# A change to a kernel

A Trainium2 kernel in raw Bass. Each change is traced through the code before it is run; then its result is given, and at the end why.

## The inputs

From the reference program:

~~~python
kernel_name = 'mk_adj_resnorm_d1_adj_r2_c4870f'
_drawn_inputs = setup_inputs
def setup_inputs(seed: int=0):
    np.random.seed(seed)
    _w = jnp.asarray
    def _rec_inputs():
        import jax
        import jax.numpy as jnp
        _gk = jax.random.key(seed)
        x = -0.001547 + 1.001 * jax.random.normal(jax.random.fold_in(_gk, 1), (1354, 64), jnp.float32)
        _w = (1.0 + jnp.arange(1354, dtype=jnp.float32)) ** (-0.5)
        _w = _w / _w.mean()
        _pij = jnp.clip(0.0118168 * _w[:, None] * _w[None, :], 0.0, 1.0)
        _a = jax.random.uniform(jax.random.fold_in(_gk, 2), (1354, 1354)) < _pij
        _a = jnp.logical_or(_a, jnp.eye(1354, dtype=bool))
        _af = _a.astype(jnp.float32)
        _af = _af * jax.random.uniform(jax.random.fold_in(_gk, 3), (1354, 1354), jnp.float32, 0.05, 1)
        adj = _af
        return (x, adj)
    x, adj = _rec_inputs()
    def _L0_gnn_setup():
        import jax, jax.numpy as jnp
        import numpy as np
        def _laplacian(A):
            d = jnp.sum(A, axis=-1)
            dinv = 1.0 / jnp.sqrt(d)
            return A * dinv[:, None] * dinv[None, :]
        def _poly(A, theta):
            t = jax.nn.sigmoid(theta)
            N = A.shape[-1]
            P = jnp.eye(N, dtype=A.dtype)
            seg = P
            for i in range(theta.shape[0]):
                seg = seg @ A
                P = P + seg * t[i]
            return P
        key = jax.random.key(seed)
        k1, k2, k3, k4 = jax.random.split(key, 4)
        N, DIN, DOUT, K_CHEB = (2048, 64, 64, 2)
        return {'x': jax.random.normal(k1, (N, DIN), dtype=jnp.float32), 'A': jax.random.uniform(k2, (N, N), dtype=jnp.float32), 'theta': jax.random.normal(k3, (K_CHEB,), dtype=jnp.float32), 'W': jax.random.normal(k4, (DOUT, DIN), dtype=jnp.float32) / np.float32(np.sqrt(DIN)), 'b': jnp.zeros((DOUT,), dtype=jnp.float32), 'k': 4}
    _L0_gnn_all = _L0_gnn_setup()
    _L0_gnn_in = {k: v for k, v in _L0_gnn_all.items() if k in ('theta', 'W', 'b')}
    del _L0_gnn_all
    return {'x': x, 'adj': adj, 'L0_gnn_theta': _L0_gnn_in['theta'], 'L0_gnn_W': _L0_gnn_in['W'], 'L0_gnn_b': _L0_gnn_in['b']}
def setup_inputs(seed=0):
    import zlib
    import numpy as np
    out = dict(_drawn_inputs(seed))
    spreads = {'L0_gnn_b': (0.0, 0.1)}
    factors = {'L0_gnn_theta': 64.0}
    for name, (base, spread) in spreads.items():
        noise = np.random.default_rng([zlib.crc32(name.encode()), seed]).standard_normal(out[name].shape)
        drawn = base * np.exp(spread * noise) if base else spread * noise
        out[name] = jnp.asarray(drawn.astype(out[name].dtype))
    for name, factor in factors.items():
        out[name] = (out[name] * factor).astype(out[name].dtype)
    return out
~~~

## The kernel

This version passes the check below.

~~~python
import concourse.bass as bass
from concourse import mybir
from concourse.alu_op_type import AluOpType as ALU
from contextlib import ExitStack
def build_poly_top4_gnn(nc, x, x_t, adj, theta, w_t, b, out):
    fp32, fp16, bf16, u32 = mybir.dt.float32, mybir.dt.float16, mybir.dt.bfloat16, mybir.dt.uint32
    ACT = mybir.ActivationFunctionType
    N, C = x.shape
    P = 128
    T = -(-N // P)
    LAST = N - (T - 1) * P
    K1 = P - LAST
    K2 = 2 * LAST - K1
    BX, BL = T + 1, T - 1
    NX = BX * P
    PITCH = (T - 1) * P + 16 * -(-LAST // 16)
    BANK = 512
    CHUNKS = [(c, min(c + BANK, N)) for c in range(0, N, BANK)]
    S = 2.0 ** 15
    TOPK = 4
    NT = 2
    LAST_CHUNKS = [(0, 2 * BANK, N), (0, 0, BANK), (0, BANK, 2 * BANK - P), (1, 2 * BANK - P, 2 * BANK)]
    HI_BY_VECTOR = [0, 2, 5, 8]
    SLOTS = 3
    EPS = 1e-5
    rows = lambda t: P if t < T - 1 else LAST
    ctx = ExitStack()
    with ctx:
        sb = lambda name, shape, dt: ctx.enter_context(nc.sbuf_tensor(name, shape, dt))
        sem = lambda name: ctx.enter_context(nc.semaphore(name))
        A = sb("A", [P, T, N], fp32)
        RX = sb("RX", [P, T, NX], fp16)
        RL = sb("RL", [P, T, N], fp16)
        RT = sb("RT", [P, BX + BL, PITCH], fp16)
        prod = sb("prod", [P, SLOTS, N], fp32)
        row_a = sb("row_a", [P, N], fp32)
        row_b = sb("row_b", [P, N], fp32)
        ident = sb("ident", [P, P], fp16)
        dS = sb("dS", [P, T], fp32)
        rdS = sb("rdS", [P, T], fp32)
        c0 = sb("c0", [P, T], fp32)
        Dp = sb("Dp", [P, 32], fp32)
        Up = sb("Up", [P, 32], fp32)
        Fp = sb("Fp", [P, 32], fp32)
        col_t = sb("col_t", [P, 32], fp32)
        uraw = sb("uraw", [P, T], fp32)
        wraw = sb("wraw", [P, T], fp32)
        rD = sb("rD", [P, T], fp32)
        d2 = sb("d2", [P, T], fp32)
        E = sb("E", [P, T], fp32)
        G = sb("G", [P, T], fp32)
        th = sb("th", [P, 2], fp32)
        t01 = sb("t01", [P, 2], fp32)
        t0s = sb("t0s", [P, 1], fp32)
        t1s = sb("t1s", [P, 1], fp32)
        eps = sb("eps", [P, 1], fp32)
        b_row = sb("b_row", [P, C], fp32)
        top = sb("top", [P, 8], fp32)
        tops = sb("tops", [P, 4, 8], fp32)
        idx = sb("idx", [P, 2, 8], u32)
        wgt = sb("wgt", [P, 2, TOPK], fp32)
        stats = sb("stats", [P, 6], fp32)
        mv = sb("mv", [P, 2, 2], fp32)
        std = sb("std", [P, 2], fp32)
        rstd = sb("rstd", [P, 1], fp32)
        xt_sb = prod[0:C, 0, :]
        y_sb = prod[:, 1, 0:T * C]
        wt_sb = prod[0:C, 2, 0:C]
        z = row_b[:, 0:2 * TOPK * C].rearrange("p (s k c) -> p s k c", s=2, k=TOPK)
        xres = row_b[:, 512:512 + T * C].rearrange("p (t c) -> p t c", t=T)
        o = row_b[:, 512 + T * C:512 + T * C + 2 * C].rearrange("p (s c) -> p s c", s=2)
        acc = ctx.enter_context(nc.psum_tensor("acc", [P, 2, 3 * BANK], fp32))
        tp = ctx.enter_context(nc.psum_tensor("tp", [P, 2, 8 * P], fp16))
        y_dram = nc.dram_tensor("y_scratch", (N, C), fp32, kind="Internal").ap()
        col_dram = [nc.dram_tensor(f"col_scratch{n}", (T * P,), fp32, kind="Internal").ap() for n in range(3)]
        adj_landed = [sem(f"adj_landed{t}") for t in range(T)]
        small_landed = sem("small_landed")
        theta_landed = sem("theta_landed")
        b_landed = sem("b_landed")
        xres_landed = sem("xres_landed")
        cleared = sem("cleared")
        ident0 = sem("ident0")
        ident_ready = sem("ident_ready")
        cols_set = sem("cols_set")
        sums_ready = sem("sums_ready")
        rd_ready = sem("rd_ready")
        hi_ready = sem("hi_ready")
        lo_ready = sem("lo_ready")
        t_ready = sem("t_ready")
        t0_ready = sem("t0_ready")
        y_acc = sem("y_acc")
        y_copied = sem("y_copied")
        y_stored = sem("y_stored")
        tp_ready = sem("tp_ready")
        tp_copied = sem("tp_copied")
        rt_landed = [sem(f"rt_landed{t}") for t in range(NT, T)]
        rt_ready = sem("rt_ready")
        mixed_ready = sem("mixed_ready")
        dup_landed = sem("dup_landed")
        hi_own = sem("hi_own")
        uraw_done = sem("uraw_done")
        spare_sqrt = sem("spare_sqrt")
        acc_ready = sem("acc_ready")
        last_chunk = sem("last_chunk")
        prod_ready = sem("prod_ready")
        slot_free = sem("slot_free")
        D_ready = sem("D_ready")
        E_ready = sem("E_ready")
        rd2_ready = sem("rd2_ready")
        colt_ready = sem("colt_ready")
        col_stored = [sem(f"col_stored{n}") for n in range(3)]
        row_landed = [sem(f"row_landed{n}") for n in range(3)]
        row_free = sem("row_free")
        picks_ready = sem("picks_ready")
        z_landed = [sem(f"z_landed{n}") for n in range(2)]
        z_used = sem("z_used")
        mv_ready = sem("mv_ready")
        std_ready = sem("std_ready")
        o_ready = sem("o_ready")
        o_stored = [sem(f"o_stored{n}") for n in range(2)]
        dve_done = sem("dve_done")
        block = ctx.enter_context(nc.Block())
        @block.sync
        def _(sp):
            for t in range(T):
                sp.dma_start(A[0:rows(t), t, :], adj[t * P:t * P + rows(t), :]).then_inc(adj_landed[t], 16)
                if t == 1:
                    sp.dma_start(xt_sb, x_t[:, :]).then_inc(small_landed, 16)
                    sp.dma_start(wt_sb, w_t[:, :]).then_inc(small_landed, 16)
            sp.dma_start(th[:, :], theta.partition_broadcast(P)).then_inc(theta_landed, 16)
            sp.dma_start(b_row[:, :], b.partition_broadcast(P)).then_inc(b_landed, 16)
            def transpose_by_dma(i):
                n = P if i < T - 1 else PITCH - (T - 1) * P
                sp.wait_ge(mixed_ready, i + 1)
                if i == T - 1:
                    sp.wait_ge(dup_landed, 32)
                sp.dma_start_transpose(RT[:, 0:BX, i * P:i * P + n], RX[0:n, i, :]).then_inc(rt_landed[i - NT], 16)
                sp.dma_start_transpose(RT[:, BX:BX + BL, i * P:i * P + n],
                                       RL[0:n, i, 0:BL * P]).then_inc(rt_landed[i - NT], 16)
            def to_every_partition(n, row):
                sp.wait_ge(colt_ready, n + 1)
                for q in range(4):
                    dst = col_dram[n].rearrange("(t q c) -> q t c", q=4, c=32)[q]
                    sp.dma_start(dst, col_t[32 * q:32 * q + T, :]).then_inc(col_stored[n], 16)
                sp.wait_ge(col_stored[n], 64)
                if n == 2:
                    sp.wait_ge(row_free, T)
                sp.dma_start(row[:, :], col_dram[n][0:N].partition_broadcast(P)).then_inc(row_landed[n], 16)
            def transposed(tiles):
                for i in tiles:
                    sp.wait_ge(rt_landed[i - NT], 32)
                    sp.sem_inc(rt_ready, 1)
            transpose_by_dma(2)
            transpose_by_dma(3)
            to_every_partition(0, row_a)
            sp.wait_ge(lo_ready, T)
            sp.dma_start(RX[LAST:P, T - 1, 0:N], RX[0:K1, T - 1, 0:N]).then_inc(dup_landed, 16)
            sp.dma_start(RL[LAST:K2, T - 1, :], RX[K1:LAST, T - 1, 0:N]).then_inc(dup_landed, 16)
            for i in range(4, 7):
                transpose_by_dma(i)
            transposed(range(NT, 7))
            to_every_partition(1, row_b)
            for i in range(7, T):
                transpose_by_dma(i)
            transposed(range(7, T))
            to_every_partition(2, row_a)
            sp.dma_start(xres[:, 0:T - 1, :], x[0:(T - 1) * P, :].rearrange("(t p) c -> p t c", p=P)).then_inc(xres_landed, 16)
            sp.dma_start(xres[0:LAST, T - 1, :], x[(T - 1) * P:N, :]).then_inc(xres_landed, 16)
            for i in range(T):
                sp.wait_ge(o_ready, i + 1)
                sp.dma_start(out[i * P:i * P + rows(i), :], o[0:rows(i), i % 2, :]).then_inc(o_stored[i % 2], 16)
            sp.wait_ge(o_stored[0], 16 * (T - T // 2))
            sp.wait_ge(o_stored[1], 16 * (T // 2))
        @block.gpsimd
        def _(pool):
            nc.gpsimd.memset(ident[:, :], 0.0).then_inc(ident0, 1)
            pool.wait_ge(ident0, 1)
            nc.gpsimd.affine_select(out=ident[:, :], in_=ident[:, :], compare_op=ALU.not_equal, fill=1.0,
                                    base=0, pattern=[[-1, P]], channel_multiplier=1).then_inc(ident_ready, 1)
            nc.gpsimd.memset(RX[:, :, N:NX], 0.0).then_inc(cleared, 1)
            pool.wait_ge(cleared, 1)
            for t in range(T):
                m, c = rows(t), N - LAST
                pool.wait_ge(lo_ready, t + 1)
                nc.gpsimd.tensor_copy(RX[0:m, t, N:N + K1], RL[0:m, t, c:c + K1])
                nc.gpsimd.tensor_copy(RX[0:m, t, N + K1:N + P], RX[0:m, t, c:N])
                nc.gpsimd.tensor_copy(RX[0:m, t, N + P:N + P + LAST - K1], RL[0:m, t, c + K1:N]).then_inc(mixed_ready, 1)
            pool.wait_ge(y_stored, 32)
            for i in range(T):
                m = rows(i)
                pool.wait_ge(picks_ready, i + 1)
                if i >= 2:
                    pool.wait_ge(z_used, i - 1)
                for k in range(TOPK):
                    pool.indirect_dma_start(z[0:m, i % 2, k, :], None, y_dram[:, :],
                                            bass.IndirectOffsetOnAxis(ap=idx[0:m, i % 2, k:k + 1], axis=0)
                                            ).then_inc(z_landed[i % 2], 16)
        @block.scalar
        def _(act):
            def row_sum(t):
                m = rows(t)
                act.wait_ge(adj_landed[t], 16)
                nc.scalar.activation(RX[0:m, t, 0:N], A[0:m, t, :], ACT.Copy, scale=1.0 / S,
                                     accum_out=dS[0:m, t:t + 1]).then_inc(sums_ready, 1)
            def hi_part(t):
                if t in HI_BY_VECTOR:
                    return
                m = rows(t)
                act.wait_ge(rd_ready, t + 1)
                nc.scalar.activation(RX[0:m, t, 0:N], A[0:m, t, :], ACT.Copy,
                                     scale=rdS[0:m, t:t + 1]).then_inc(hi_ready, 1)
            act.wait_ge(cols_set, 1)
            row_sum(0)
            for t in range(1, T):
                row_sum(t)
                hi_part(t - 1)
                if t == 3:
                    act.wait_ge(y_acc, 1)
                    nc.scalar.activation(y_sb[:, 0:(T - 1) * C], acc[:, 1, 0:(T - 1) * C], ACT.Copy).then_inc(y_copied, 1)
                    nc.scalar.activation(y_sb[0:LAST, (T - 1) * C:T * C], acc[0:LAST, 1, (T - 1) * C:T * C],
                                         ACT.Copy).then_inc(y_copied, 1)
                    act.wait_ge(y_copied, 2)
                    act.dma_start(y_dram[0:(T - 1) * P, :].rearrange("(t p) c -> p t c", p=P),
                                  y_sb[:, 0:(T - 1) * C].rearrange("p (t c) -> p t c", c=C)).then_inc(y_stored, 16)
                    act.dma_start(y_dram[(T - 1) * P:N, :],
                                  y_sb[0:LAST, (T - 1) * C:T * C]).then_inc(y_stored, 16)
            act.wait_ge(cols_set, 2)
            act.wait_ge(rd_ready, T)
            nc.scalar.activation(Dp[:, 0:T], rdS[:, :], ACT.Sqrt, scale=1.0 / S).then_inc(D_ready, 1)
            hi_part(T - 1)
            act.wait_ge(theta_landed, 16)
            nc.scalar.activation(t01[:, :], th[:, :], ACT.Sigmoid).then_inc(t_ready, 1)
            nc.scalar.activation(std[:, 0:1], eps[:, :], ACT.Sqrt).then_inc(spare_sqrt, 1)
            def take_product(i):
                g, s, m = i % 2, i % SLOTS, rows(i)
                act.wait_ge(acc_ready, i + 1)
                if i < SLOTS:
                    act.wait_ge(y_stored, 32)
                else:
                    act.wait_ge(slot_free, i - SLOTS + 1)
                nc.scalar.activation(prod[0:m, s, :], acc[0:m, g, 0:N], ACT.Copy,
                                     scale=t1s[0:m, :]).then_inc(prod_ready, 1)
            def take_std(i):
                m = rows(i)
                act.wait_ge(mv_ready, i + 1)
                nc.scalar.activation(std[0:m, i % 2:i % 2 + 1], mv[0:m, i % 2, 1:2], ACT.Sqrt,
                                     bias=eps[0:m, :]).then_inc(std_ready, 1)
            act.wait_ge(t0_ready, 1)
            for i in range(SLOTS):
                take_product(i)
            act.wait_ge(rd2_ready, 1)
            nc.scalar.activation(E[:, :], d2[:, :], ACT.Sqrt).then_inc(E_ready, 1)
            act.wait_ge(spare_sqrt, 1)
            take_product(3)
            take_std(0)
            take_product(4)
            take_std(1)
            for i in range(5, T - 1):
                take_std(i - 3)
                take_product(i)
            take_std(T - 4)
            act.wait_ge(slot_free, T - SLOTS)
            for c, (g, a, z_) in enumerate(LAST_CHUNKS):
                act.wait_ge(last_chunk, c + 1)
                nc.scalar.activation(prod[0:LAST, (T - 1) % SLOTS, a:z_], acc[0:LAST, g, a:z_],
                                     ACT.Copy, scale=t1s[0:LAST, :]).then_inc(prod_ready, 1)
                if c < 2:
                    take_std(T - 3 + c)
            take_std(T - 1)
        @block.vector
        def _(dve):
            count = [0]
            def then(ins):
                count[0] += 1
                ins.then_inc(dve_done, 1)
                dve.wait_ge(dve_done, count[0])
            nc.vector.memset(dS[:, :], 1.0)
            nc.vector.memset(uraw[:, :], 1.0)
            nc.vector.memset(wraw[:, :], 1.0)
            nc.vector.memset(rdS[:, :], 1.0).then_inc(cols_set, 1)
            nc.vector.memset(eps[:, :], EPS)
            nc.vector.memset(Up[:, :], 0.0)
            nc.vector.memset(Fp[:, :], 0.0)
            nc.vector.memset(Dp[:, :], 0.0).then_inc(cols_set, 1)
            dve.wait_ge(cols_set, 2)
            def reciprocal_sum(t):
                m = rows(t)
                dve.wait_ge(sums_ready, t + 1)
                nc.vector.reciprocal(rdS[0:m, t:t + 1], dS[0:m, t:t + 1]).then_inc(rd_ready, 1)
            def lo_part(t):
                m = rows(t)
                if t in HI_BY_VECTOR:
                    dve.wait_ge(rd_ready, t + 1)
                    nc.vector.tensor_scalar(RX[0:m, t, 0:N], A[0:m, t, :], rdS[0:m, t:t + 1], None,
                                            ALU.mult).then_inc(hi_own, 1)
                    dve.wait_ge(hi_own, HI_BY_VECTOR.index(t) + 1)
                else:
                    dve.wait_ge(hi_ready, len([u for u in range(t + 1) if u not in HI_BY_VECTOR]))
                nc.vector.scalar_tensor_tensor(out=RL[0:m, t, :], in0=A[0:m, t, :], scalar=rdS[0:m, t:t + 1],
                                               in1=RX[0:m, t, 0:N], op0=ALU.mult, op1=ALU.subtract
                                               ).then_inc(lo_ready, 1)
            fills = [(b0, min(b0 + 8, BX + BL)) for b0 in range(0, BX + BL, 8)]
            EMPTY_AFTER = [1, 3]
            reciprocal_sum(0)
            for t in range(T):
                if t + 1 < T:
                    reciprocal_sum(t + 1)
                lo_part(t)
                if t in EMPTY_AFTER:
                    i = EMPTY_AFTER.index(t)
                    for n, (b0, b1) in enumerate(fills):
                        f = len(fills) * i + n
                        dve.wait_ge(tp_ready, f + 1)
                        nc.vector.tensor_copy(RT[:, b0:b1, i * P:(i + 1) * P],
                                              tp[:, f % 2, 0:(b1 - b0) * P].rearrange("p (b c) -> p b c", c=P)
                                              ).then_inc(tp_copied, 1)
                if t == T - 2:
                    dve.wait_ge(D_ready, 1)
                    nc.vector.transpose(col_t[:, :], Dp[:, :]).then_inc(colt_ready, 1)
            dve.wait_ge(t_ready, 1)
            nc.vector.tensor_scalar(t1s[:, :], t01[:, 1:2], 1.0 / (S * S), None, ALU.mult).then_inc(t0_ready, 1)
            then(nc.vector.tensor_scalar(t0s[:, :], t01[:, 0:1], 1.0 / S, None, ALU.mult))
            nc.vector.tensor_scalar(c0[:, :], rdS[:, :], t0s[:, :], None, ALU.mult)
            nc.vector.reciprocal(rD[:, :], Dp[:, 0:T])
            def times_row(sums, row, spare, done):
                halves = spare[:, :].bitcast(bf16).rearrange("p (h c) -> p h c", h=2)
                for t in range(T):
                    m = rows(t)
                    if t >= 2:
                        dve.wait_ge(done, t - 1)
                    nc.vector.scalar_tensor_tensor(out=halves[0:m, t % 2, :], in0=A[0:m, t, :], scalar=1.0,
                                                   in1=row[0:m, :], op0=ALU.mult, op1=ALU.mult,
                                                   accum_out=sums[0:m, t:t + 1]).then_inc(done, 1)
                dve.wait_ge(done, T)
            dve.wait_ge(row_landed[0], 16)
            times_row(uraw, row_a, row_b, uraw_done)
            then(nc.vector.scalar_tensor_tensor(out=Up[:, 0:T], in0=uraw[:, :], scalar=1.0 / S, in1=rdS[:, :],
                                                op0=ALU.mult, op1=ALU.mult))
            dve.wait_ge(col_stored[0], 64)
            nc.vector.transpose(col_t[:, :], Up[:, :]).then_inc(colt_ready, 1)
            dve.wait_ge(row_landed[1], 16)
            times_row(wraw, row_b, row_a, row_free)
            then(nc.vector.scalar_tensor_tensor(out=wraw[:, :], in0=wraw[:, :], scalar=1.0 / S, in1=rdS[:, :],
                                                op0=ALU.mult, op1=ALU.mult))
            then(nc.vector.tensor_scalar(wraw[:, :], wraw[:, :], t01[:, 1:2], None, ALU.mult))
            then(nc.vector.scalar_tensor_tensor(out=d2[:, :], in0=Up[:, 0:T], scalar=t01[:, 0:1], in1=wraw[:, :],
                                                op0=ALU.mult, op1=ALU.add))
            then(nc.vector.tensor_tensor(d2[:, :], d2[:, :], rD[:, :], ALU.mult))
            then(nc.vector.tensor_scalar(d2[:, :], d2[:, :], 1.0, None, ALU.add))
            nc.vector.reciprocal(d2[:, :], d2[:, :]).then_inc(rd2_ready, 1)
            dve.wait_ge(E_ready, 1)
            then(nc.vector.tensor_tensor(Fp[:, 0:T], E[:, :], Dp[:, 0:T], ALU.mult))
            dve.wait_ge(col_stored[1], 64)
            nc.vector.transpose(col_t[:, :], Fp[:, :]).then_inc(colt_ready, 1)
            nc.vector.tensor_tensor(G[:, :], E[:, :], rD[:, :], ALU.mult)
            def add_first_order(i, a, z_):
                m, s = rows(i), i % SLOTS
                then(nc.vector.scalar_tensor_tensor(out=prod[0:m, s, a:z_], in0=A[0:m, i, a:z_],
                                                    scalar=c0[0:m, i:i + 1], in1=prod[0:m, s, a:z_],
                                                    op0=ALU.mult, op1=ALU.add))
                if a <= i * P < z_:
                    then(nc.vector.tensor_tensor(prod[0:m, s, i * P:i * P + m], prod[0:m, s, i * P:i * P + m],
                                                 ident[0:m, 0:m], ALU.add))
            def scale_columns(i, a, z_):
                m, s = rows(i), i % SLOTS
                then(nc.vector.tensor_tensor(prod[0:m, s, a:z_], prod[0:m, s, a:z_], row_a[0:m, a:z_], ALU.mult))
            def pick(i):
                m, s = rows(i), i % SLOTS
                if i >= 2:
                    dve.wait_ge(z_landed[i % 2], 64 * (i // 2))
                nc.vector.max_index(idx[0:m, i % 2, :], top[0:m, :], prod[0:m, s, :]).then_inc(slot_free, 1)
                nc.vector.tensor_scalar(wgt[0:m, i % 2, :], top[0:m, 0:TOPK], G[0:m, i:i + 1], None,
                                        ALU.mult).then_inc(picks_ready, 1)
            def combine(i):
                m, s = rows(i), i % 2
                dve.wait_ge(z_landed[s], 64 * (i // 2 + 1))
                dve.wait_ge(picks_ready, i + 1)
                if i >= 2:
                    dve.wait_ge(o_stored[s], 16 * (i // 2))
                src = xres[0:m, i, :]
                for k in range(TOPK):
                    ins = nc.vector.scalar_tensor_tensor(out=o[0:m, s, :], in0=z[0:m, s, k, :],
                                                         scalar=wgt[0:m, s, k:k + 1], in1=src,
                                                         op0=ALU.mult, op1=ALU.add)
                    if k == TOPK - 1:
                        ins.then_inc(z_used, 1)
                        dve.wait_ge(z_used, i + 1)
                    else:
                        then(ins)
                    src = o[0:m, s, :]
                then(nc.vector.bn_stats(stats[0:m, :], o[0:m, s, :]))
                nc.vector.bn_aggr(mv[0:m, s, :], stats[0:m, :]).then_inc(mv_ready, 1)
            def normalise(i):
                m, s = rows(i), i % 2
                dve.wait_ge(std_ready, i + 1)
                then(nc.vector.reciprocal(rstd[0:m, :], std[0:m, s:s + 1]))
                nc.vector.tensor_scalar(o[0:m, s, :], o[0:m, s, :], mv[0:m, s, 0:1], rstd[0:m, :],
                                        ALU.subtract, ALU.mult).then_inc(o_ready, 1)
            for i in range(T - 1):
                dve.wait_ge(prod_ready, i + 1)
                add_first_order(i, 0, N)
                if i == 0:
                    dve.wait_ge(row_landed[2], 16)
                scale_columns(i, 0, N)
                then(nc.vector.max(top[0:P, :], prod[:, i % SLOTS, :]))
                pick(i)
                if i == 0:
                    dve.wait_ge(xres_landed, 32)
                    dve.wait_ge(b_landed, 16)
                    nc.vector.tensor_tensor(xres[:, 0:T - 1, :], xres[:, 0:T - 1, :],
                                            b_row[:, :].unsqueeze(1).to_broadcast([P, T - 1, C]), ALU.add)
                    then(nc.vector.tensor_tensor(xres[0:LAST, T - 1, :], xres[0:LAST, T - 1, :],
                                                 b_row[0:LAST, :], ALU.add))
                if i >= 2:
                    normalise(i - 2)
                if i >= 1:
                    combine(i - 1)
            for c, (_, a, z_) in enumerate(LAST_CHUNKS):
                dve.wait_ge(prod_ready, T + c)
                add_first_order(T - 1, a, z_)
                scale_columns(T - 1, a, z_)
                then(nc.vector.max(tops[0:LAST, c, :], prod[0:LAST, (T - 1) % SLOTS, a:z_]))
                if c == 0:
                    normalise(T - 3)
                    combine(T - 2)
                if c == 1:
                    normalise(T - 2)
            then(nc.vector.max(top[0:LAST, :], tops[0:LAST, :, :]))
            pick(T - 1)
            combine(T - 1)
            normalise(T - 1)
        @block.tensor
        def _(pe):
            pe.wait_ge(small_landed, 32)
            for t in range(T):
                m = rows(t)
                last = nc.tensor.matmul(acc[0:m, 1, t * C:(t + 1) * C], xt_sb[:, t * P:t * P + m], wt_sb,
                                        start=True, stop=True)
            last.then_inc(y_acc, 1)
            pe.wait_ge(ident_ready, 1)
            def transpose_rows(t):
                pe.wait_ge(lo_ready, t + 1)
                for n, b0 in enumerate(range(0, BX + BL, 8)):
                    f = 3 * t + n
                    if n == 1:
                        pe.wait_ge(mixed_ready, t + 1)
                    if f >= 2:
                        pe.wait_ge(tp_copied, f - 1)
                    for j in range(b0, min(b0 + 8, BX + BL)):
                        src = RX[:, t, j * P:(j + 1) * P] if j < BX else RL[:, t, (j - BX) * P:(j - BX + 1) * P]
                        last = nc.tensor.transpose(tp[:, f % 2, (j - b0) * P:(j - b0 + 1) * P], src, ident[:, :])
                    last.then_inc(tp_ready, 1)
            def products(place, i, m, k, chunks=CHUNKS):
                if k < T - 1:
                    terms = [(P, k, RX), (P, k, RL), (P, BX + k, RX)]
                else:
                    terms = [(P, T - 1, RX), (K2, T, RL)]
                for n, (rows_k, block_k, moving) in enumerate(terms):
                    for a, z_ in chunks:
                        last = nc.tensor.matmul(acc[0:m, place, a:z_], RT[0:rows_k, block_k, bass.ds(i * P, m)],
                                                moving[0:rows_k, k, a:z_],
                                                start=k == 0 and n == 0, stop=k == T - 1 and n == len(terms) - 1)
                return last
            transpose_rows(0)
            pe.wait_ge(tp_copied, 3)
            products(0, 0, P, 0)
            pe.wait_ge(lo_ready, 2)
            products(0, 0, P, 1)
            transpose_rows(1)
            pe.wait_ge(tp_copied, 6)
            pe.wait_ge(y_copied, 2)
            products(1, 1, P, 0)
            products(1, 1, P, 1)
            for k in range(2, T):
                pe.wait_ge(lo_ready, k + 1)
                if k == T - 1:
                    pe.wait_ge(dup_landed, 32)
                last0 = products(0, 0, P, k)
                last1 = products(1, 1, P, k)
            last0.then_inc(acc_ready, 1)
            last1.then_inc(acc_ready, 1)
            with pe.Fori(2, T - 2, 2) as i:
                for h in range(2):
                    pe.wait_ge(prod_ready, i + (h - 1))
                    pe.wait_ge(rt_ready, i + (h - 1))
                    for k in range(T):
                        last = products(h, i + h, P, k)
                    last.then_inc(acc_ready, 1)
            pe.wait_ge(rt_ready, T - NT)
            for c, (g, a, z_) in enumerate(LAST_CHUNKS):
                pe.wait_ge(prod_ready, T - 2 + g)
                for k in range(T):
                    last = products(g, T - 1, LAST, k, [(a, z_)])
                last.then_inc(last_chunk, 1)
    return nc
def kernel(x, adj, L0_gnn_theta, L0_gnn_W, L0_gnn_b):
    import numpy as np
    import concourse.bacc as bacc
    from concourse.bass_utils import run_bass_kernel_spmd
    nc = bacc.Bacc("TRN2", target_bir_lowering=False, num_devices=1)
    x, adj, w = np.asarray(x), np.asarray(adj), np.asarray(L0_gnn_W)
    arrays = {
        "x_dram": np.ascontiguousarray(x),
        "xt_dram": np.ascontiguousarray(x.T),
        "adj_dram": np.ascontiguousarray(adj),
        "theta_dram": np.ascontiguousarray(L0_gnn_theta),
        "wt_dram": np.ascontiguousarray(w.T),
        "b_dram": np.ascontiguousarray(L0_gnn_b),
    }
    args = [nc.dram_tensor(n, a.shape, mybir.dt.from_np(a.dtype), kind="ExternalInput").ap() for n, a in arrays.items()]
    out = nc.dram_tensor("out_dram", x.shape, mybir.dt.from_np(x.dtype), kind="ExternalOutput").ap()
    build_poly_top4_gnn(nc, *args, out)
    return run_bass_kernel_spmd(nc, [arrays], core_ids=[0]).results[0]["out_dram"]
~~~

## The check

Each version is built for the chip and then run in the instruction-level simulator with its race detector on. The run must end, and the outputs must be finite and agree with the reference within bounds. A version can fail by a data race, a semaphore race, a deadlock, NaN or inf, wrong values, a read of memory that it has not written, or a refusal by the build. The simulator fills memory that was never written with NaN and refuses most reads of bytes that still belong to an earlier tile. The race detector takes semaphore waits and drains, with what follows from them, as order. Queue order serves between TensorE's matmuls and transposes, except in the row-tile case below; on another engine it does not order a compute instruction's write after an earlier compute instruction's read, whatever the distance. It also counts as data races, when nothing orders them, two engines on one PSUM bank and 32-partition quadrant, reads included; two matmuls from different row tiles of one tiling mode into one bank and quadrant; and two Pool instructions in which different Q7 cores both read or both write the same 16 partitions, the cores being counted from each operand's start partition. A wait on an engine's compute instruction covers its earlier compute instructions. Most reads of SBUF or PSUM bytes last written under another tensor's name are refused, padding included.

## Change 1, to the kernel above

~~~diff
--- before.py
+++ after.py
@@ -11,8 +11,8 @@
     LAST = N - (T - 1) * P
     K1 = P - LAST
     K2 = 2 * LAST - K1
-    BX, BL = T + 1, T - 1
-    NX = BX * P
+    BH, BL = T - 1, T + 1
+    NL = BL * P
     PITCH = (T - 1) * P + 16 * -(-LAST // 16)
     BANK = 512
     CHUNKS = [(c, min(c + BANK, N)) for c in range(0, N, BANK)]
@@ -29,9 +29,9 @@
         sb = lambda name, shape, dt: ctx.enter_context(nc.sbuf_tensor(name, shape, dt))
         sem = lambda name: ctx.enter_context(nc.semaphore(name))
         A = sb("A", [P, T, N], fp32)
-        RX = sb("RX", [P, T, NX], fp16)
-        RL = sb("RL", [P, T, N], fp16)
-        RT = sb("RT", [P, BX + BL, PITCH], fp16)
+        RH = sb("RH", [P, T, N], fp16)
+        RL = sb("RL", [P, T, NL], fp16)
+        RT = sb("RT", [P, BH + BL, PITCH], fp16)
         prod = sb("prod", [P, SLOTS, N], fp32)
         row_a = sb("row_a", [P, N], fp32)
         row_b = sb("row_b", [P, N], fp32)
@@ -120,6 +120,10 @@
         o_stored = [sem(f"o_stored{n}") for n in range(2)]
         dve_done = sem("dve_done")
         block = ctx.enter_context(nc.Block())
+        def hi_of(t):
+            if t in HI_BY_VECTOR:
+                return hi_own, HI_BY_VECTOR.index(t) + 1
+            return hi_ready, len([u for u in range(t + 1) if u not in HI_BY_VECTOR])
         @block.sync
         def _(sp):
             for t in range(T):
@@ -131,12 +135,13 @@
             sp.dma_start(b_row[:, :], b.partition_broadcast(P)).then_inc(b_landed, 16)
             def transpose_by_dma(i):
                 n = P if i < T - 1 else PITCH - (T - 1) * P
+                sp.wait_ge(lo_ready, i + 1)
                 sp.wait_ge(mixed_ready, i + 1)
                 if i == T - 1:
                     sp.wait_ge(dup_landed, 32)
-                sp.dma_start_transpose(RT[:, 0:BX, i * P:i * P + n], RX[0:n, i, :]).then_inc(rt_landed[i - NT], 16)
-                sp.dma_start_transpose(RT[:, BX:BX + BL, i * P:i * P + n],
-                                       RL[0:n, i, 0:BL * P]).then_inc(rt_landed[i - NT], 16)
+                sp.dma_start_transpose(RT[:, 0:BH, i * P:i * P + n],
+                                       RH[0:n, i, 0:BH * P]).then_inc(rt_landed[i - NT], 16)
+                sp.dma_start_transpose(RT[:, BH:BH + BL, i * P:i * P + n], RL[0:n, i, :]).then_inc(rt_landed[i - NT], 16)
             def to_every_partition(n, row):
                 sp.wait_ge(colt_ready, n + 1)
                 for q in range(4):
@@ -154,8 +159,9 @@
             transpose_by_dma(3)
             to_every_partition(0, row_a)
             sp.wait_ge(lo_ready, T)
-            sp.dma_start(RX[LAST:P, T - 1, 0:N], RX[0:K1, T - 1, 0:N]).then_inc(dup_landed, 16)
-            sp.dma_start(RL[LAST:K2, T - 1, :], RX[K1:LAST, T - 1, 0:N]).then_inc(dup_landed, 16)
+            sp.wait_ge(mixed_ready, T)
+            sp.dma_start(RH[LAST:P, T - 1, :], RH[0:K1, T - 1, :]).then_inc(dup_landed, 16)
+            sp.dma_start(RL[LAST:K2, T - 1, 0:N], RH[K1:LAST, T - 1, :]).then_inc(dup_landed, 16)
             for i in range(4, 7):
                 transpose_by_dma(i)
             transposed(range(NT, 7))
@@ -177,14 +183,14 @@
             pool.wait_ge(ident0, 1)
             nc.gpsimd.affine_select(out=ident[:, :], in_=ident[:, :], compare_op=ALU.not_equal, fill=1.0,
                                     base=0, pattern=[[-1, P]], channel_multiplier=1).then_inc(ident_ready, 1)
-            nc.gpsimd.memset(RX[:, :, N:NX], 0.0).then_inc(cleared, 1)
+            nc.gpsimd.memset(RL[:, :, N:NL], 0.0).then_inc(cleared, 1)
             pool.wait_ge(cleared, 1)
             for t in range(T):
                 m, c = rows(t), N - LAST
-                pool.wait_ge(lo_ready, t + 1)
-                nc.gpsimd.tensor_copy(RX[0:m, t, N:N + K1], RL[0:m, t, c:c + K1])
-                nc.gpsimd.tensor_copy(RX[0:m, t, N + K1:N + P], RX[0:m, t, c:N])
-                nc.gpsimd.tensor_copy(RX[0:m, t, N + P:N + P + LAST - K1], RL[0:m, t, c + K1:N]).then_inc(mixed_ready, 1)
+                pool.wait_ge(*hi_of(t))
+                nc.gpsimd.tensor_copy(RL[0:m, t, N:N + K1], RH[0:m, t, c:c + K1])
+                nc.gpsimd.tensor_copy(RL[0:m, t, N + K1:N + P], RH[0:m, t, c:N])
+                nc.gpsimd.tensor_copy(RL[0:m, t, N + P:N + K2 + K1], RH[0:m, t, c + K1:N]).then_inc(mixed_ready, 1)
             pool.wait_ge(y_stored, 32)
             for i in range(T):
                 m = rows(i)
@@ -200,20 +206,23 @@
             def row_sum(t):
                 m = rows(t)
                 act.wait_ge(adj_landed[t], 16)
-                nc.scalar.activation(RX[0:m, t, 0:N], A[0:m, t, :], ACT.Copy, scale=1.0 / S,
+                nc.scalar.activation(RH[0:m, t, :], A[0:m, t, :], ACT.Copy, scale=1.0 / S,
                                      accum_out=dS[0:m, t:t + 1]).then_inc(sums_ready, 1)
             def hi_part(t):
                 if t in HI_BY_VECTOR:
                     return
                 m = rows(t)
                 act.wait_ge(rd_ready, t + 1)
-                nc.scalar.activation(RX[0:m, t, 0:N], A[0:m, t, :], ACT.Copy,
+                nc.scalar.activation(RH[0:m, t, :], A[0:m, t, :], ACT.Copy,
                                      scale=rdS[0:m, t:t + 1]).then_inc(hi_ready, 1)
             act.wait_ge(cols_set, 1)
             row_sum(0)
-            for t in range(1, T):
+            row_sum(1)
+            hi_part(1)
+            for t in range(2, T):
                 row_sum(t)
-                hi_part(t - 1)
+                if t > 2:
+                    hi_part(t - 1)
                 if t == 3:
                     act.wait_ge(y_acc, 1)
                     nc.scalar.activation(y_sb[:, 0:(T - 1) * C], acc[:, 1, 0:(T - 1) * C], ACT.Copy).then_inc(y_copied, 1)
@@ -290,21 +299,19 @@
             def lo_part(t):
                 m = rows(t)
                 if t in HI_BY_VECTOR:
-                    dve.wait_ge(rd_ready, t + 1)
-                    nc.vector.tensor_scalar(RX[0:m, t, 0:N], A[0:m, t, :], rdS[0:m, t:t + 1], None,
+                    nc.vector.tensor_scalar(RH[0:m, t, :], A[0:m, t, :], rdS[0:m, t:t + 1], None,
                                             ALU.mult).then_inc(hi_own, 1)
-                    dve.wait_ge(hi_own, HI_BY_VECTOR.index(t) + 1)
-                else:
-                    dve.wait_ge(hi_ready, len([u for u in range(t + 1) if u not in HI_BY_VECTOR]))
-                nc.vector.scalar_tensor_tensor(out=RL[0:m, t, :], in0=A[0:m, t, :], scalar=rdS[0:m, t:t + 1],
-                                               in1=RX[0:m, t, 0:N], op0=ALU.mult, op1=ALU.subtract
-                                               ).then_inc(lo_ready, 1)
-            fills = [(b0, min(b0 + 8, BX + BL)) for b0 in range(0, BX + BL, 8)]
-            EMPTY_AFTER = [1, 3]
-            reciprocal_sum(0)
-            for t in range(T):
                 if t + 1 < T:
                     reciprocal_sum(t + 1)
+                dve.wait_ge(*hi_of(t))
+                nc.vector.scalar_tensor_tensor(out=RL[0:m, t, 0:N], in0=A[0:m, t, :], scalar=rdS[0:m, t:t + 1],
+                                               in1=RH[0:m, t, :], op0=ALU.mult, op1=ALU.subtract
+                                               ).then_inc(lo_ready, 1)
+            fills = [(b0, min(b0 + 8, BH + BL)) for b0 in range(0, BH + BL, 8)]
+            EMPTY_AFTER = [0, 2]
+            reciprocal_sum(0)
+            dve.wait_ge(rd_ready, 1)
+            for t in range(T):
                 lo_part(t)
                 if t in EMPTY_AFTER:
                     i = EMPTY_AFTER.index(t)
@@ -422,8 +429,8 @@
                 then(nc.vector.max(tops[0:LAST, c, :], prod[0:LAST, (T - 1) % SLOTS, a:z_]))
                 if c == 0:
                     normalise(T - 3)
+                if c == 1:
                     combine(T - 2)
-                if c == 1:
                     normalise(T - 2)
             then(nc.vector.max(top[0:LAST, :], tops[0:LAST, :, :]))
             pick(T - 1)
@@ -431,42 +438,45 @@
             normalise(T - 1)
         @block.tensor
         def _(pe):
+            pe.wait_ge(ident_ready, 1)
+            def transpose_blocks(t, n):
+                f = 3 * t + n
+                if f >= 2:
+                    pe.wait_ge(tp_copied, f - 1)
+                for j in range(8 * n, min(8 * n + 8, BH + BL)):
+                    src = RH[:, t, j * P:(j + 1) * P] if j < BH else RL[:, t, (j - BH) * P:(j - BH + 1) * P]
+                    last = nc.tensor.transpose(tp[:, f % 2, (j - 8 * n) * P:(j - 8 * n + 1) * P], src, ident[:, :])
+                last.then_inc(tp_ready, 1)
+            def products(place, i, m, k, chunks=CHUNKS):
+                if k < T - 1:
+                    terms = [(P, k, RH), (P, k, RL), (P, BH + k, RH)]
+                else:
+                    terms = [(P, BH + BL - 2, RH), (K2, BH + BL - 1, RL)]
+                for n, (rows_k, block_k, moving) in enumerate(terms):
+                    for a, z_ in chunks:
+                        last = nc.tensor.matmul(acc[0:m, place, a:z_], RT[0:rows_k, block_k, bass.ds(i * P, m)],
+                                                moving[0:rows_k, k, a:z_],
+                                                start=k == 0 and n == 0, stop=k == T - 1 and n == len(terms) - 1)
+                return last
+            pe.wait_ge(*hi_of(0))
+            transpose_blocks(0, 0)
             pe.wait_ge(small_landed, 32)
             for t in range(T):
                 m = rows(t)
                 last = nc.tensor.matmul(acc[0:m, 1, t * C:(t + 1) * C], xt_sb[:, t * P:t * P + m], wt_sb,
                                         start=True, stop=True)
             last.then_inc(y_acc, 1)
-            pe.wait_ge(ident_ready, 1)
-            def transpose_rows(t):
-                pe.wait_ge(lo_ready, t + 1)
-                for n, b0 in enumerate(range(0, BX + BL, 8)):
-                    f = 3 * t + n
-                    if n == 1:
-                        pe.wait_ge(mixed_ready, t + 1)
-                    if f >= 2:
-                        pe.wait_ge(tp_copied, f - 1)
-                    for j in range(b0, min(b0 + 8, BX + BL)):
-                        src = RX[:, t, j * P:(j + 1) * P] if j < BX else RL[:, t, (j - BX) * P:(j - BX + 1) * P]
-                        last = nc.tensor.transpose(tp[:, f % 2, (j - b0) * P:(j - b0 + 1) * P], src, ident[:, :])
-                    last.then_inc(tp_ready, 1)
-            def products(place, i, m, k, chunks=CHUNKS):
-                if k < T - 1:
-                    terms = [(P, k, RX), (P, k, RL), (P, BX + k, RX)]
-                else:
-                    terms = [(P, T - 1, RX), (K2, T, RL)]
-                for n, (rows_k, block_k, moving) in enumerate(terms):
-                    for a, z_ in chunks:
-                        last = nc.tensor.matmul(acc[0:m, place, a:z_], RT[0:rows_k, block_k, bass.ds(i * P, m)],
-                                                moving[0:rows_k, k, a:z_],
-                                                start=k == 0 and n == 0, stop=k == T - 1 and n == len(terms) - 1)
-                return last
-            transpose_rows(0)
+            pe.wait_ge(lo_ready, 1)
+            pe.wait_ge(mixed_ready, 1)
+            transpose_blocks(0, 1)
+            transpose_blocks(0, 2)
             pe.wait_ge(tp_copied, 3)
             products(0, 0, P, 0)
             pe.wait_ge(lo_ready, 2)
+            pe.wait_ge(mixed_ready, 2)
+            for n in range(3):
+                transpose_blocks(1, n)
             products(0, 0, P, 1)
-            transpose_rows(1)
             pe.wait_ge(tp_copied, 6)
             pe.wait_ge(y_copied, 2)
             products(1, 1, P, 0)
~~~

### Trace

1. Hunks in order.
- Constants: BX, NX become BH = T-1, BL = T+1, NL = BL*P.
- SBUF: RX, RL become RH [P,T,N] and RL [P,T,NL]. RT keeps BH+BL blocks.
- `hi_of(t)` returns a semaphore and a count, from hi_own or hi_ready.
- SP: added lo_ready wait, swapped transposes, swapped duplicate DMAs, added `mixed_ready, T` wait.
- Pool: memset and mixed copies now write RL, and the mixed copies start after `hi_of(t)`.
- ACT: writes RH; hi_part(1) moves before row_sum(2).
- DVE: `lo_part` loses `dve.wait_ge(rd_ready, t + 1)`; reciprocal_sum(t+1) moves inside it; a single `rd_ready, 1` wait precedes the loop; EMPTY_AFTER becomes [0, 2].
- DVE tail: combine(T-2) moves to c == 1.
- PE: transposes split into fills, y matmuls after fill 0, tile-1 transposes before products(0,0,P,1).

2. Numbers: N=1354, T=11, LAST=74, K1=54, K2=94, BH=10, BL=12, NL=1536, PITCH=1360. Per partition RH takes 11·1354·2 = 29788 bytes and RL takes 33792. These are the old two sizes exchanged, so the space does not grow.

3. Does the packed last block still compute the same sum? RL block 10 (columns 1280..1407) holds lo[0..73], then hi[0..53] from `RL[0:m, t, N:N + K1]`. Columns 1408..1481 hold hi[0..73]. Columns 1482..1501 hold hi[54..73], since N+K2+K1 = 1502 and both sides have 20 elements. RT blocks 20 and 21 receive these. The moving RH tile 10 has rows 0..73 hi and rows 74..127 a copy of hi rows 0..53, giving lo·hi complete and hi·hi for 54 rows. The moving RL has 0..73 lo and 74..93 hi rows 54..73, giving hi·lo complete and hi·hi for the other 20. All three terms are present once. For k=3: (3,RH), (3,RL), (13,RH), correct.

4. Is anything unwritten read? The DMA transpose of tile 10 takes n = 1360-1280 = 80 rows. RH rows 74..79 come from the first duplicate and RL rows 74..79 from the second for columns 0:N. Columns N:NL were cleared on all partitions by `memset(RL[:, :, N:NL], 0.0)`. SP has waited for `dup_landed, 32`. The destination pitch of 2720 bytes is 85·32. The source row pitch of 2708 bytes was already that of the transposed RL, and the 32-byte rule is stated for SBUF without naming a side; the RT destination keeps its aligned form. Both transposes stay on SP, one stream.

5. Pool copies. They read only RH and write RL beyond N, while DVE writes RL[...,0:N], so the bytes are disjoint. The `cleared` wait separates memset and copies. There is no Pool read of Pool output, and every operand starts at partition 0. The waits are hi_own 1 for t=0, hi_ready 1 for t=1, hi_own 2 for t=2, hi_ready 2 for t=3, hi_own 3 for t=5 and hi_ready 7 for t=10. ACT produces 1,3,4,6,7,9,10 in that order, so the counts match.

6. ACT order: row_sum(0), row_sum(1), hi_part(1), row_sum(2), row_sum(3), hi_part(2) empty, row_sum(4), hi_part(3), and on to hi_part(9), then hi_part(10). None is lost or doubled. Does hi_part(1) block? It needs rd_ready 2, issued inside lo_part(0) before any wait on ACT's later work. The earlier RH[1] write is finished, because reciprocal(1) waited for sums_ready 2.

7. PE and PSUM. Fill 0 takes RH blocks 0..7 after hi_own 1. Fills 1 and 2 need lo_ready 1 and mixed_ready 1; fill 2 reuses slot 0 after tp_copied 1. DVE empties these after lo_part(0). For tile 1, f=3 waits for tp_copied 2, f=4 for 3 and f=5 for 4. The copy of f=3 comes after lo_part(2), which needs sums_ready 4. ACT issues row_sum(3) before waiting for y_acc, and y_acc needs only small_landed, behind adjacency tile 1 in SP's order. No cycle appears. The moved products use other banks.

8. Tail. At c=1 DVE waits for prod_ready 12, which ACT raises before take_std(9). combine(9) then raises mv_ready 10, take_std(9) gives std_ready 10, and normalise(9) continues. Pool's gather for i=10 needs z_used 9, from combine(8). This closes.

9. The removed `dve.wait_ge(rd_ready, t + 1)`. The new `tensor_scalar(RH[0:m, t, :], A[...], rdS[0:m, t:t + 1], ...)` reads a column that DVE's own `reciprocal(rdS[0:m, t:t + 1], ...)` wrote. What separates them?
- t=0: `dve.wait_ge(rd_ready, 1)` covers it.
- t=2: lo_part(1) issues reciprocal(2) (increment 3 of rd_ready), waits for hi_of(1) = hi_ready 1, and issues the lo operation. lo_part(2) then immediately issues the multiply reading rdS[:,2]. hi_ready 1 comes from hi_part(1), which waited only for rd_ready 2, and it precedes row_sum(2) on ACT. It cannot imply the third reciprocal.
- t=5: reciprocal(5) is issued in lo_part(4). The wait is hi_ready 3, whose hi_part(4) required rd_ready 5, not 6.
- t=8: hi_of(7) gives hi_ready 5, requiring rd_ready 8, not 9.
EMPTY_AFTER adds waits only after t=0 and t=2, none in these gaps.

10. Can something else order them? One DVE instruction, the lo part of t-1, stands between, with no increment of it awaited. The Trainium skill's Vector page says that DVE's pipeline flush is not a visibility fence for a same-engine read-after-write of a per-partition scalar. It also says that one intervening DVE operation removed the staleness when measured, so values would probably be right. The check, however, takes waits and drains as order, with queue order serving TensorE. The kernel itself waits at a distance elsewhere: `act.wait_ge(spare_sqrt, 1)` before std is rewritten, and `dve.wait_ge(done, t - 1)` two operations later. The pair is therefore left unordered.

11. Other consumers of rdS in the same function: for non-vector t, hi_of(t) implies rd_ready t+1 through ACT. For vector t, the lo read follows the hi_own wait, which covers the earlier reciprocal. Only the first read at t = 2, 5, 8 is exposed. The write of RH by DVE after ACT's row_sum(t) is ordered by the sums_ready wait preceding reciprocal(t).

12. Weighing: layout, counts, slots and liveness hold. The forecast is a data race on rdS column 2 between reciprocal(2) and the hi multiply, first met at t=2 on every schedule. The remaining doubt is whether the detector accepts a read after a write on Vector with one instruction between; the stated rules grant no such allowance.

Verdict before the run: it fails with a data race (chance of passing: 30 in 100).

### Result

The version failed with a data race.

~~~text
RaceCondition: Single-core race (core 0)
READ(rdS) without proper synchronization with prior op WRITE(rdS) which is DVE instruction #16, but this READ is only synchronized with DVE instructions through #13.
Prior Instruction I-522 : DVE Reciprocal wait:S[sums_ready]>=3 out=[dt.float32@rdS_set+2:[[11, 128], [1, 1]]] in=[dt.float32@dS_set+2:[[11, 128], [1, 1]]]  update:S[rd_ready]++1
Current Instruction I-525 : DVE TensorScalarPtr out=[dt.float16@RH_set+2708:[[14894, 128], [1, 1354]]] in=[dt.float32@A_set+2708:[[14894, 128], [1, 1354]], dt.float32@rdS_set+2:[[11, 128], [1, 1]]] op0=AluOpType.mult reverse0=False op1=AluOpType.bypass reverse1=False apply_transpose=False is_tensor_scalar_addr=False is_scalar_tensor_tensor=False is_tensor_tensor_scan=False negate_second_output=False  update:S[hi_own]++1
Prior Instruction Traceback:
  File
~~~

## Trying a fix

Step 9 found this fault. The message's Reciprocal, DVE instruction #16, increments `rd_ready` after `sums_ready` reaches 3 and writes `rdS` column 2; the multiply into `RH` at offset 2708 is `lo_part(2)`, synchronized only through #13. The deleted `rd_ready` wait must return, serving t = 5 and 8 too.

~~~diff
--- before.py
+++ after.py
@@ -300,4 +300,5 @@
                 m = rows(t)
                 if t in HI_BY_VECTOR:
+                    dve.wait_ge(rd_ready, t + 1)
                     nc.vector.tensor_scalar(RH[0:m, t, :], A[0:m, t, :], rdS[0:m, t:t + 1], None,
                                             ALU.mult).then_inc(hi_own, 1)
~~~

Before each Vector multiply, reciprocals 0 through t have been issued, so `rd_ready` can reach t + 1 without later work and no deadlock arises. The wait orders the read of `rdS` at t = 2, 5 and 8. No count or space total changes. The first failure came early, so a race in the `RL` packing, the transposes or the moved `combine(T - 2)` could still show, but their recounted waits hold. Chance of passing: 87 in 100.

The patched version passed the check.

The run confirms that the returned wait removes the reported race and that no other showed; the patched version was not run on a chip. The wait orders each multiply after its reciprocal, so it cures the fault. At t = 2, 5 and 8 the multiply can no longer be issued before that reciprocal completes. At t = 0 the wait repeats the `dve.wait_ge(rd_ready, 1)` kept before the loop, which could go.

## Why change 1 failed

The deciding rule is the stated check's: waits and drains, with what follows from them, give order, and Vector queue order does not, even with one operation between. Before the change, `dve.wait_ge(rd_ready, t + 1)` stood in front of the multiply.

On a chip, the Trainium skill's Vector page reports that a scalar read directly after its write is stale, but that one intervening DVE operation removes this. Here the lo operation intervenes, so likely only the checker objects.

The trace in hindsight. The forecast was right, and step 9 decided it. Its counts for t = 5 (`hi_ready` 3, `rd_ready` 5) and t = 8 (`hi_ready` 5, `rd_ready` 8) hold on recount.

Step 7 is false where it says "y_acc needs only small_landed". The PE first waits for `ident_ready` and `hi_of(0)`, which is `hi_own` 1, and issues fill 0. None of these needs ACT's work after `row_sum(3)`, so there is still no cycle.

The result settles the doubt of steps 10 and 12: the detector grants no allowance for one Vector instruction in between. The patched version's pass supports the trace's conclusions on layout, slots and tail.

To carry over. When a Vector producer is hoisted an iteration ahead and its wait is replaced by one before the loop, compute for each consumer which semaphore value its remaining waits imply. A neighbouring tile's wait may stop one increment short.
